# A change to a kernel

A Trainium2 kernel in raw Bass. Each change is traced through the code before it is run; then its result is given, and at the end why.

## The inputs

From the reference program:

~~~python
kernel_name = 'mk_conv_preact_d4_conv_nchw128_c5f77c'
~~~

The reference program's inputs, by name, type and shape:

~~~text
x: float32 [8, 128, 56, 56]
L0_conv_W_qkv: float32 [128, 384]
L0_conv_b_qkv: float32 [384]
L0_conv_lepe_w: float32 [128, 1, 3, 3]
L0_conv_lepe_b: float32 [128]
L0_conv_W_o: float32 [128, 128]
L0_conv_b_o: float32 [128]
L1_conv_gamma: float32 [128]
L1_conv_beta: float32 [128]
L1_conv_w_in: float32 [256, 128]
L1_conv_b_in: float32 [256]
L1_conv_w_ih: float32 [512, 256]
L1_conv_b_ih: float32 [512]
L1_conv_w_hh: float32 [512, 512]
L1_conv_b_hh: float32 [512]
L1_conv_w_out: float32 [128, 512]
L1_conv_b_out: float32 [128]
L2_conv_w3: float32 [128, 128, 3, 3]
L2_conv_w1: float32 [128, 128]
L2_conv_b: float32 [128, 128]
L3_conv_w1: float32 [128, 128, 3, 3]
L3_conv_w2: float32 [128, 128, 3, 3]
L3_conv_gamma1: float32 [128]
L3_conv_beta1: float32 [128]
L3_conv_mean1: float32 [128]
L3_conv_var1: float32 [128]
L3_conv_gamma2: float32 [128]
L3_conv_beta2: float32 [128]
L3_conv_mean2: float32 [128]
L3_conv_var2: float32 [128]
~~~

## The kernel

This version passes the check below. Parts that the changes do not touch are left out, as marked.

~~~python
import concourse.bass as bass
from concourse import mybir
from contextlib import ExitStack
F32 = mybir.dt.float32
F32R = mybir.dt.float32r
U32 = mybir.dt.uint32
ACT = mybir.ActivationFunctionType
ALU = mybir.AluOpType
AXX = mybir.AxisListType.X
B, C, H, W = 8, 128, 56, 56
HW = H * W
ROWS = 8
# ... lines 13 to 44 left out
def rsqrt_vector(e, r, v, tmp, done, d0):
# ... lines 46 to 48 left out
    e.tensor_tensor(tmp, v, r, ALU.mult).then_inc(done, 1)
    e.wait_ge(done, d0 + 2)
    e.tensor_tensor(tmp, tmp, r, ALU.mult).then_inc(done, 1)
    e.wait_ge(done, d0 + 3)
    e.tensor_scalar(tmp, tmp, -0.5, 1.5, ALU.mult, ALU.add).then_inc(done, 1)
    e.wait_ge(done, d0 + 4)
    e.tensor_tensor(r, r, tmp, ALU.mult).then_inc(done, 1)
    e.wait_ge(done, d0 + 5)
def rnn(nc, mk, a, X, bank, A, Bb, gn_tensor, gn_vector, gn_scalar, x1_dram, g_dram, s_gd, s_mvw, passed):
    CH = 2 * COLS
    with ExitStack() as ctx:
        sb, _, sem = mk(ctx)
# ... lines 61 to 67 left out
        ones = sb("ones", [128, 1])
# ... lines 69 to 72 left out
        pin = [sb(f"w_in_{k}", [C, RIN], F32R) for k in ("hi", "lo")]
        pih = [sb(f"w_ih_{k}", [128, NI, RH], F32R) for k in ("hi", "lo")]
        pout = [sb(f"w_out_{k}", [128, NH, C], F32R) for k in ("hi", "lo")]
        xa = sb("xa", [C, 2, COLS])
        xp = [sb(f"xa_{k}", [C, 2, 2, COLS], F32R) for k in ("hi", "lo")]
        tz = sb("tz", [128, 2, NI, CH])
        inp = sb("inp", [128, NI, CH])
        ip = [sb(f"inp_{k}", [128, 2, NI, CH], F32R) for k in ("hi", "lo")]
        h = sb("h", [128, 4, NH, COLS])
        hp = [sb(f"h_{k}", [128, 4, NH, COLS], F32R) for k in ("hi", "lo")]
# ... lines 83 to 87 left out
        s_w = sem("rnn_weights_loaded")
# ... lines 89 to 96 left out
        s_wh, s_ws = sem("weights_hi_ready"), sem("weights_split")
        s_st = sem("x2_piece_stats")
        x2s = sb("x2_stats", [C, B * NBLK * 6])
        s_y, s_yd = sem("y_product"), sem("y_added")
        s_seed, s_mid = sem("start_states"), sem("mid_state_saved")
# ... lines 102 to 149 left out
        def tensor_pair(pe, P, I, q, y=None, more=True, save=False, seeded=None):
# ... lines 151 to 163 left out
        def pre_tanh(act, I, q):
            act.wait_ge(s_pre, I + 3)
            act.wait_ge(s_inp, I + 1)
            for i in range(NI):
                act.activation(tz[:, q, i, :], bank[4 + q][:, i * CH:(i + 1) * CH], ACT.Tanh, bias=b_in[:, i:i + 1])\
                    .then_inc(s_tz, 1)
        def save_gates(act, k, q):
            act.wait_ge(s_gw[q], k * 16 + 16)
            for m in range(NH):
                act.wait_ge(s_gt, (k * 2 + q) * NH + m + 1)
                act.activation(gst[:, q, m, :], bank[m][:, 0:CH], ACT.Copy).then_inc(s_gs, 1)
        def state(act, P, q, tt, Y):
            if Y is not None:
                act.wait_ge(s_sp, Y * 2 + tt + 1)
            for m in range(NH):
                act.wait_ge(s_g, P * 8 + tt * 4 + m + 17)
                act.activation(h[:, 2 * q + tt, m, :], bank[m][:, tt * COLS:(tt + 1) * COLS], ACT.Tanh,
                               bias=bg[:, 0, m:m + 1]).then_inc(s_h, 1)
        def scalar_pair(act, P, I, q, Y=None, more=True, kept=False):
# ... lines 183 to 185 left out
            if kept:
                act.wait_ge(s_mid, 1)
# ... lines 188 to 198 left out
        def normalise(dve, I, q, tok):
            dve.wait_ge(s_xa, I + 1)
            dve.tensor_tensor(xa[:], xcols(tok), A2[:].rearrange("p n s -> p (n s)").unsqueeze(1)
                              .to_broadcast([C, 2, COLS]), ALU.mult).then_inc(s_xm, 1)
            dve.wait_ge(s_xm, I * 3 + 1)
            dve.tensor_tensor(xa[:], xa[:], B2[:].rearrange("p n s -> p (n s)").unsqueeze(1)
                              .to_broadcast([C, 2, COLS]), ALU.add).then_inc(s_xm, 1)
# ... lines 206 to 225 left out
        def vector_pair(dve, P, I, q, tok, y=None, more=2):
# ... lines 227 to 232 left out
        def restore_gates(dve, P, k, q, first=False):
            dve.wait_ge(s_gl[q], k * 16 + 16)
            for m in range(NH):
                dve.wait_ge(s_h, P * 8 + m + 1)
                if first:
# ... lines 238 to 301 left out
        def piece_stats(dve, n, nth, piece, Y0):
            dve.wait_ge(s_yd, nth * (STAT // 2) + (Y0 + STAT // 2 + 2))
            passed(dve)
            dve.bn_stats(x2s[:, bass.ds((n * NBLK + piece) * 6, 6)],
                         X[:, bass.ds(n * HW + piece * STAT, HW)].rearrange("p (s l) -> p s l", l=L)[:, :, 0:STAT])\
                .then_inc(s_st, 1)
# ... lines 308 to 311 left out
        def first_vector(dve):
# ... lines 313 to 323 left out
            with dve.Fori(1, NBLK - W7 - 1) as nth:
                with dve.Fori(0, RS) as r:
                    body(nth * RS + r + WB, True, True)
                    piece_stats(dve, r, nth - 1, nth + (W7 - 1), 0)
                piece_stats(dve, RS, nth - 1, nth + (W7 - 1), 0)
# ... lines 329 to 334 left out
        def second_vector(dve):
            def body(k, first=False):
                P = k * 2 + PM
                restore_gates(dve, P, k, 0, first)
                add_y(dve, P - 1 - PW, 1, L - 2 if first else k * 4 - 2)
# ... lines 340 to 355 left out
            dve.wait_ge(s_st, B * NBLK)
            passed(dve)
        def again_vector(dve, P0, I0, Y0, st0):
# ... lines 359 to 380 left out
            dve.wait_ge(s_st, st0 + B * NBLK)
# ... lines 382 to 385 left out
        with nc.Block() as block:
            @block.sync
            def _(sp):
                for dst, src in ((w_in[:], a["w_in"]), (w_ih[:], a["w_ih"]), (w_hh[:], a["w_hh"]), (w_out[:], a["w_out"]),
                                 (vecs[:, 0:1], a["gamma"]), (vecs[:, 1:2], a["beta"]), (vecs[:, 2:3], a["b_out"]),
                                 (b_in[:], a["b_in"]), (bg[:, 0, :], a["b_ih"]), (bg[:, 1, :], a["b_hh"])):
                    sp.dma_start(dst, src, allow_slow_non_contiguous=True).then_inc(s_w, 16)
# ... lines 393 to 410 left out
                with sp.If(bad > 0):
                    with sp.Fori(0, SEG - 1) as r:
                        sp.wait_ge(s_yd, r * PM + PM + 2)
                        passed(sp)
                        sp.wait_ge(s_st, r * (B * NBLK) + B * NBLK)
# ... lines 416 to 419 left out
            def _(pool):
# ... lines 421 to 428 left out
                pool.memset(ones[:], 1.0).then_inc(s_verp, 1)
                pool.wait_ge(s_w, 16 * NWL)
                for n, (w, parts) in enumerate(((w_in, pin), (w_ih, pih), (w_out, pout))):
                    pool.wait_ge(s_wh, n + 1)
                    pool.tensor_tensor(parts[1][:], w[:], parts[0][:].bitcast(F32), ALU.subtract).then_inc(s_ws, 1)
                pool.wait_ge(s_h, 4 + NH * WARM)
                pool.tensor_copy(mid[:], h[:, 3]).then_inc(s_mid, 1)
# ... lines 436 to 442 left out
            def _(act):
                gn_scalar(act, 0)
                act.wait_ge(s_w, 16 * NWL)
                for w, parts in ((w_in, pin), (w_ih, pih), (w_out, pout)):
                    act.activation(parts[0][:], w[:], ACT.Copy).then_inc(s_wh, 1)
# ... lines 448 to 459 left out
            def _(dve):
# ... lines 461 to 463 left out
                dve.wait_ge(s_w, 16 * NWL)
# ... lines 465 to 469 left out
                link(dve.tensor_tensor(e1[:], A[:], mvi[:, :, 0], ALU.mult))
                link(dve.tensor_tensor(e1[:], e1[:], Bb[:], ALU.add))
                link(dve.tensor_reduce(mu[:, 0:1], e1[:], AXX, ALU.add))
                link(dve.tensor_scalar(mu[:, 0:1], mu[:, 0:1], 1.0 / B, None, ALU.mult))
                link(dve.tensor_scalar(e1[:], e1[:], mu[:, 0:1], None, ALU.subtract))
                link(dve.tensor_tensor(e1[:], e1[:], e1[:], ALU.mult))
                link(dve.tensor_tensor(e2[:], A[:], A[:], ALU.mult))
                link(dve.tensor_tensor(e2[:], e2[:], mvi[:, :, 1], ALU.mult))
                link(dve.tensor_tensor(e2[:], e2[:], e1[:], ALU.add))
                link(dve.tensor_reduce(mu[:, 1:2], e2[:], AXX, ALU.add))
                link(dve.tensor_scalar(mu[:, 1:2], mu[:, 1:2], 1.0 / B, BN_EPS, ALU.mult, ALU.add))
# ... lines 481 to 483 left out
                link(dve.tensor_tensor(mu[:, 2:3], mu[:, 2:3], vecs[:, 0:1], ALU.mult))
                link(dve.tensor_scalar(e1[:], A[:], mu[:, 2:3], None, ALU.mult))
                link(dve.tensor_scalar(e2[:], Bb[:], mu[:, 0:1], mu[:, 2:3], ALU.subtract, ALU.mult))
                link(dve.tensor_scalar(e2[:], e2[:], vecs[:, 1:2], None, ALU.add))
                link(dve.tensor_copy(A2[:], e1[:].unsqueeze(2).to_broadcast([C, B, SEG])))
                link(dve.tensor_copy(B2[:], e2[:].unsqueeze(2).to_broadcast([C, B, SEG])))
# ... lines 490 to 496 left out
                dve.wait_ge(s_mid, 1)
# ... lines 498 to 500 left out
                dve.tensor_tensor(d, d, d, ALU.mult).then_inc(s_ver, 1)
# ... lines 502 to 517 left out
                        dve.tensor_copy(h[:, 3, :, 1:COLS], start[:, :, 0:COLS - 1]).then_inc(s_seed, 1)
                        dve.wait_ge(s_seed, r * 3 + 8)
                        dve.memset(hs[:, 3, :, :, 0:1], 0.0).then_inc(s_seed, 1)
                        dve.wait_ge(s_rel, r * 16 + 16)
                        again_vector(dve, r * PM + PA, r * PM + PM, r * PM + PM, r * (B * NBLK) + B * NBLK)
                for n in range(B):
                    dve.bn_aggr(mvi[:, n, :], x2s[:, n * NBLK * 6:(n + 1) * NBLK * 6]).then_inc(s_mvw, 1)
            @block.tensor
            def _(pe):
                gn_tensor(pe, 0)
                pe.wait_ge(s_w, 16 * NWL)
                pe.wait_ge(s_ws, 3)
                first_tensor(pe)
                second_tensor(pe)
                pe.wait_ge(s_ver, 4)
                pe.wait_ge(s_verp, 1)
                pe.matmul(bank[0][0:1, 0:1], okc[:, 0:1], ones[:], start=True, stop=True).then_inc(s_verp, 1)
                pe.wait_ge(s_flag, 1)
                bad = pe.value_load(flag[0:1, 0:1], min_val=0, max_val=1)
                with pe.If(bad > 0):
                    with pe.Fori(0, SEG - 1) as r:
                        again_tensor(pe, r * PM + PA, r * PM + PM, r * PM + PM, r * 3 + 9)
def split_product(pe, ps, w, x, first, last):
    pe.matmul(ps, w[0], x[0], start=first, stop=False)
    pe.matmul(ps, w[0], x[1], start=False, stop=False)
    return pe.matmul(ps, w[1], x[0], start=False, stop=last)
BORDERS = 4
def zero_border(e, pad, done):
    for edge in (0, H + 1):
        e.memset(pad[:, :, edge, :].bitcast(F32), 0.0).then_inc(done, 1)
    for edge in (0, W + 1):
        e.memset(pad[:, :, 1:1 + H, edge:edge + 1].bitcast(F32), 0.0).then_inc(done, 1)
RB = 14
NRB = H // RB
TW = W // 2
PART = RB * W
PROD = RB * TW
VROWS = RB + 2
VLEN = VROWS * TW
POINTS = (0, 3, 1, 2)
SLOT = {j: i for i, j in enumerate(POINTS)}
ORDER = (1, 2, 0, 3)
def split_points(dve, raw, tmp, u_hi, u_lo, done, d0):
    w = raw.rearrange("p (y x) c -> p y x c", y=3)
    even, both = tmp[:, 0:384].rearrange("p (y c) -> p y c", y=3), tmp[:, 384:1152].rearrange("p (y e c) -> p y e c", y=3, e=2)
    hi, lo = (u[:].rearrange("p (y s) c -> p y s c", y=3) for u in (u_hi, u_lo))
    dve.tensor_tensor(even, w[:, :, 0, :], w[:, :, 2, :], ALU.add).then_inc(done, 1)
    dve.wait_ge(done, d0 + 1)
    dve.tensor_scalar(even, even, 0.5, None, ALU.mult).then_inc(done, 1)
    dve.wait_ge(done, d0 + 2)
    for e, half in enumerate((0.5, -0.5)):
        dve.scalar_tensor_tensor(both[:, :, e, :], w[:, :, 1, :], half, even, ALU.mult, ALU.add).then_inc(done, 1)
    dve.tensor_copy(hi[:, :, 0:2, :], w[:, :, 0:3:2, :]).then_inc(done, 1)
    dve.wait_ge(done, d0 + 4)
    dve.tensor_copy(hi[:, :, 2:4, :], both).then_inc(done, 1)
    dve.wait_ge(done, d0 + 6)
    dve.tensor_tensor(lo[:, :, 0:2, :], w[:, :, 0:3:2, :], hi[:, :, 0:2, :].bitcast(F32), ALU.subtract).then_inc(done, 1)
    dve.tensor_tensor(lo[:, :, 2:4, :], both, hi[:, :, 2:4, :].bitcast(F32), ALU.subtract).then_inc(done, 1)
SPLIT_STEPS = 8
def masked_conv(nc, mk, a, X, bank, A, Bb, gn_tensor, gn_vector, gn_scalar, s_gd, s_bst, s_mvw, image_stats, passed):
    NQ = NRB * B
    with ExitStack() as ctx:
        sb, _, sem = mk(ctx)
        w3 = sb("w3", [C, 9, C])
        w1 = sb("w1", [C, C])
        on, off = sb("on_grid", [C, C]), sb("off_grid", [C, C])
        b2 = sb("b2", [C, C])
        bsum = sb("bsum", [C, 1])
        u_hi, u_lo = sb("u_hi", [C, 12, C], F32R), sb("u_lo", [C, 12, C], F32R)
# ... lines 587 to 599 stand in the diff
            return t[:, 2 * h:2 * h + 2, :]
        with nc.Block() as block:
            @block.sync
            def _(sp):
                for dst, src in ((w3[:], a["w3"]), (w1[:], a["w1"]), (on[:], a["on_grid"]), (off[:], a["off_grid"]),
                                 (b2[:], a["b2"])):
                    sp.dma_start(dst, src).then_inc(s_w, 16)
            @block.gpsimd
            def _(pool):
                def lo(q):
                    for h in range(2):
# ... lines 611 to 630 stand in the diff
                act.wait_ge(s_gd, 2 * GN_DVE)
                def z_block(n, b):
                    if n >= 2:
                        act.wait_ge(s_pt, 2 * NRB * (n - 1))
                    act.activation(z[:, n % 2, 1 + b * RB:1 + (b + 1) * RB, 1:1 + W],
                                   xrows(n * NRB + b).rearrange("p (r c) -> p r c", c=W), ACT.Identity,
                                   bias=Bb[:, n:n + 1], scale=A[:, n:n + 1]).then_inc(s_z, 1)
                def hi(q):
                    if q >= 3:
                        act.wait_ge(s_m, 4 * (q - 2))
# ... lines 641 to 652 stand in the diff
                z_block(0, 2)
# ... lines 654 to 663 stand in the diff
                        z_block(n + 1, b)
            @block.vector
            def _(dve):
                gn_vector(dve, 1)
                dve.wait_ge(s_w, 80)
                dve.tensor_tensor(w3[:], w3[:], on[:].unsqueeze(1).to_broadcast([C, 9, C]), ALU.mult).then_inc(s_wr, 1)
                dve.tensor_tensor(w1[:], w1[:], off[:], ALU.mult).then_inc(s_wr, 1)
                dve.wait_ge(s_wr, 2)
                dve.tensor_tensor(w3[:, 4, :], w3[:, 4, :], w1[:], ALU.add).then_inc(s_wr, 1)
                dve.tensor_reduce(bsum[:], b2[:], AXX, ALU.add).then_inc(s_wr, 1)
                dve.wait_ge(s_wr, 3)
                def points(q):
                    n, b = divmod(q, NRB)
                    dve.wait_ge(s_z, n * NRB + min(b + 1, NRB - 1) + 1)
                    src = z[:, n % 2]
                    d = [src[:, b * RB:b * RB + VROWS, k:k + W:2] for k in range(3)] + \
                        [src[:, b * RB:b * RB + VROWS, 3:3 + W - 1:2]]
                    t = [pts[:, s, :].rearrange("p (r t) -> p r t", t=TW) for s in range(4)]
                    if q:
                        dve.wait_ge(s_lo, 2 * q - 1)
                    dve.tensor_tensor(t[SLOT[0]], d[0], d[2], ALU.subtract)
                    dve.tensor_tensor(t[SLOT[3]], d[1], d[3], ALU.subtract).then_inc(s_pt, 1)
                    if q:
                        dve.wait_ge(s_lo, 2 * q)
                    dve.tensor_tensor(t[SLOT[1]], d[1], d[2], ALU.add)
# ... lines 689 to 711 stand in the diff
                        ins.then_inc(s_bst, 1)
                        image_stats(dve, n, n + B, stats)
                split_points(dve, w3[:], pts[:].rearrange("p s k -> p (s k)"), u_hi, u_lo, s_u, 0)
                dve.wait_ge(s_u, SPLIT_STEPS)
                points(0)
                points(1)
                for q in range(NQ):
                    if q:
                        last_output(q - 1)
# ... lines 721 to 730 stand in the diff
                gn_tensor(pe, 1)
                pe.wait_ge(s_u, SPLIT_STEPS)
# ... lines 733 to 740 stand in the diff
                            at = slice(dy * TW, dy * TW + PROD)
                            ins = split_product(pe, bank[4 * (q % 2) + j][:, 0:PROD], (u_hi[:, k, :], u_lo[:, k, :]),
                                                (v[:, q % 3, 0, SLOT[j], at], v[:, q % 3, 1, SLOT[j], at]), dy == 0, dy == 2)
                        ins.then_inc(s_m, 1)
def conv_pair(nc, mk, a, X, bank, A, Bb, gn_tensor, gn_vector, gn_scalar, xblk, passed, s_gd, out):
    NQ = 2 * NRB * B
    with ExitStack() as ctx:
        sb, _, sem = mk(ctx)
        bnv = sb("bnv", [C, 8])
        sv = sb("sv", [C, 2])
# ... lines 751 to 756 stand in the diff
        pts = sb("points", [C, 4, VLEN])
        v = sb("v_ring", [C, 3, 2, 4, VLEN], F32R)
        y = sb("y_ring", [C, 2, PART])
        s_w, s_z0 = sem("pair_weights_loaded"), sem("pair_pads_zero")
# ... lines 761 to 767 stand in the diff
               for i in range(2)]
        yp = [y[:, i].rearrange("p (k e) -> p k e", e=2) for i in range(2)]
        def block_of(q):
            n, r = divmod(q, 2 * NRB)
            return n, r // NRB, r % NRB
        def nth(q):
            n, _, b = block_of(q)
# ... lines 775 to 793 stand in the diff
            def _(pool):
                def zero(pad):
                    for edge in (0, H + 1):
                        pool.memset(pad[:, edge, :], 0.0).then_inc(s_z0, 1)
                    for edge in (0, W + 1):
                        pool.memset(pad[:, 1:1 + H, edge:edge + 1], 0.0).then_inc(s_z0, 1)
                def lo(q):
                    for h in range(2):
# ... lines 802 to 807 stand in the diff
                pool.wait_ge(s_u, 2 * SPLIT_STEPS)
                zero(mid)
                for q in range(2, NQ):
                    lo(q)
            @block.scalar
            def _(act):
                gn_scalar(act, 2)
                act.wait_ge(s_k, 1)
                act.activation(root[:], tmp[:], ACT.Sqrt).then_inc(s_kr, 1)
                act.wait_ge(s_gd, 3 * GN_DVE)
                def z_block(n, b):
                    if n:
                        act.wait_ge(s_pt, 2 * (2 * NRB * (n - 1) + NRB))
                    act.activation(z[:, 1 + b * RB:1 + (b + 1) * RB, 1:1 + W],
                                   xrows(n, b).rearrange("p (r c) -> p r c", c=W), ACT.Identity,
                                   bias=Bb[:, n:n + 1], scale=A[:, n:n + 1]).then_inc(s_z, 1)
                def hi(q):
                    if q >= 3:
                        act.wait_ge(s_m, 4 * (q - 2))
                    for h in range(2):
# ... lines 828 to 844 stand in the diff
                                       bias=tv[:, 0:1], scale=sv[:, 0:1]).then_inc(s_mid, 1)
                act.wait_ge(s_z0, BORDERS)
                z_block(0, 0)
                z_block(0, 1)
                z_block(0, 2)
                hi(0)
                z_block(0, 3)
                hi(1)
                act.wait_ge(s_k, 10)
                for q in range(NQ):
                    n, r = divmod(q, 2 * NRB)
                    if q == 1:
                        act.wait_ge(s_z0, 2 * BORDERS)
                    if q:
                        finish(q - 1)
                    first(q)
                    if q + 2 < NQ:
# ... lines 862 to 872 stand in the diff
                dve.tensor_tensor(sv[:], root[:], v4[:, :, 0], ALU.mult).then_inc(s_k, 1)
                dve.wait_ge(s_k, 7)
                dve.tensor_tensor(tmp[:], sv[:], v4[:, :, 2], ALU.mult).then_inc(s_k, 1)
                dve.wait_ge(s_k, 8)
# ... lines 877 to 882 stand in the diff
                    dve.wait_ge(ready, n * NRB + min(b + 1, NRB - 1) + 1)
                    d = [src[:, b * RB:b * RB + VROWS, k:k + W:2] for k in range(3)] + \
                        [src[:, b * RB:b * RB + VROWS, 3:3 + W - 1:2]]
                    t = [pts[:, s, :].rearrange("p (r t) -> p r t", t=TW) for s in range(4)]
                    if q:
                        dve.wait_ge(s_lo, 2 * q - 1)
                    dve.tensor_tensor(t[SLOT[0]], d[0], d[2], ALU.subtract)
                    dve.tensor_tensor(t[SLOT[3]], d[1], d[3], ALU.subtract).then_inc(s_pt, 1)
                    if q:
                        dve.wait_ge(s_lo, 2 * q)
                    dve.tensor_tensor(t[SLOT[1]], d[1], d[2], ALU.add)
                    dve.tensor_tensor(t[SLOT[2]], d[2], d[1], ALU.subtract).then_inc(s_pt, 1)
# ... lines 895 to 939 stand in the diff
                    if q == NRB:
# ... lines 941 to 948 stand in the diff
                            at = slice(dy * TW, dy * TW + PROD)
                            ins = split_product(pe, bank[4 * (q % 2) + j][:, 0:PROD], (u[i][0][:, k, :], u[i][1][:, k, :]),
                                                (v[:, q % 3, 0, SLOT[j], at], v[:, q % 3, 1, SLOT[j], at]), dy == 0, dy == 2)
                        ins.then_inc(s_m, 1)
def program(nc, a, out, last_stage=4):
    root = ExitStack()
    with root:
        def mk(ctx):
            def sb(n, s, d=F32):
                return ctx.enter_context(nc.sbuf_tensor(n, s, d))
            def ps(n, s, d=F32):
                return ctx.enter_context(nc.psum_tensor(n, s, d))
            def sem(n):
                return ctx.enter_context(nc.semaphore(n))
            return sb, ps, sem
        sb, psm, sem = mk(root)
        x_in = a["x"].rearrange("n c h w -> n c (h w)")
        x1_dram = nc.dram_tensor("x1_backup", [B, C, HW], F32, kind="Internal").ap()
        g_dram = nc.dram_tensor("first_gates", [PW, 128, NH * 2 * COLS], F32, kind="Internal").ap()
        v_img = nc.dram_tensor("v_padded", [C, H + 2, W + 2], F32, kind="Internal").ap()
        v_dram = nc.dram_tensor("v_windows", [B * P2, W2, C], F32, kind="Internal").ap()
        s_root = sem("groupnorm_root")
        s_passed = sem("waits_passed")
        s_w4 = sem("group_matrix_loaded")
        X = sb("X", [C, B * HW + L])
        bank = [psm(f"bank{i}", [128, 512]) for i in range(8)]
        t = {k: sb(k, [C, B]) for k in ("gn_gm", "gn_d", "gn_v")}
        t["group4"] = sb("group4", [C, C])
        mv = sb("mv", [C, B, 2])
        A = sb("A", [C, B])
        Bb = sb("Bb", [C, B])
        bn = sb("bn", [C, NBLK, 6])
        mv1 = sb("mv1", [C, 2])
        gm, gd, gv, group4 = t["gn_gm"], t["gn_d"], t["gn_v"], t["group4"]
        s_gd = sem("groupnorm_vector")
        s_gp = sem("groupnorm_tensor")
        s_mv1 = sem("image_aggregated")
        s_bst = sem("block_stats")
        s_mvw = sem("image_stats")
        def passed(e):
            e.sem_inc(s_passed, 1)
        def gn_tensor(e, g):
            e.wait_ge(s_mvw, B * (g + 1))
            e.wait_ge(s_w4, 16)
            e.matmul(bank[7][:, 0:B], group4[:], mv[:, :, 0], start=True, stop=True).then_inc(s_gp, 1)
            e.wait_ge(s_gd, GN_DVE * g + 4)
            e.matmul(bank[7][:, 0:B], group4[:], gv[:], start=True, stop=True).then_inc(s_gp, 1)
        def gn_vector(e, g):
            d0 = GN_DVE * g
            e.wait_ge(s_mvw, B * (g + 1))
            e.wait_ge(s_gp, GN_PE * g + 1)
            e.tensor_copy(gm[:], bank[7][:, 0:B]).then_inc(s_gd, 1)
            e.wait_ge(s_gd, d0 + 1)
            e.tensor_tensor(gd[:], mv[:, :, 0], gm[:], ALU.subtract).then_inc(s_gd, 1)
            e.wait_ge(s_gd, d0 + 2)
            e.tensor_tensor(gv[:], gd[:], gd[:], ALU.mult).then_inc(s_gd, 1)
            e.wait_ge(s_gd, d0 + 3)
            e.tensor_tensor(gv[:], gv[:], mv[:, :, 1], ALU.add).then_inc(s_gd, 1)
            e.wait_ge(s_gp, GN_PE * g + 2)
            e.tensor_scalar(gv[:], bank[7][:, 0:B], GN_EPS, None, ALU.add).then_inc(s_gd, 1)
            e.wait_ge(s_root, g + 1)
            rsqrt_vector(e, A[:], gv[:], gd[:], s_gd, d0 + 5)
            e.scalar_tensor_tensor(Bb[:], gm[:], -1.0, A[:], ALU.mult, ALU.mult).then_inc(s_gd, 1)
            e.wait_ge(s_gd, d0 + 11)
        def gn_scalar(e, g):
            e.wait_ge(s_gd, GN_DVE * g + 5)
            e.activation(A[:], gv[:], ACT.Sqrt).then_inc(s_root, 1)
        def image_stats(e, n, done, stats=bn):
# ... lines 1017 to 1020 left out
            e.tensor_copy(mv[:, bass.ds(n, 1), :], mv1[:].unsqueeze(1)).then_inc(s_mvw, 1)
        def xblk(n, b):
            return X[:, bass.ds(n * HW + b * BLK, BLK)]
        with ExitStack() as c0:
# ... lines 1025 to 1031 left out
            s_w = sem("weights_loaded")
# ... lines 1033 to 1040 left out
            s_wp, s_ws = sem("window_sums_product"), sem("window_sums_ready")
# ... lines 1042 to 1065 left out
            ident = sb("ident", [C, C])
# ... lines 1067 to 1109 left out
            def input_mean(dve, m):
# ... lines 1111 to 1116 left out
                dve.scalar_tensor_tensor(iv, it, it, mi[:, 1:2], ALU.mult, ALU.add).then_inc(s_id, 1)
# ... lines 1118 to 1126 left out
            def input_scale(dve, m):
# ... lines 1128 to 1130 left out
                dve.scalar_tensor_tensor(it, im, -1.0, ir, ALU.mult, ALU.mult).then_inc(s_id, 1)
                dve.tensor_copy(A[:, bass.ds(m, 1)], ir).then_inc(s_id, 1)
# ... lines 1133 to 1141 left out
            with nc.Block() as block:
                @block.sync
                def _(sp):
                    sp.dma_start(group4[:], a["group4"]).then_inc(s_w4, 16)
                    sp.dma_start(X[:, 0:HW], x_in[0]).then_inc(s_ldx[0], 16)
                    for dst, src in ((w_qkv[:], a["w_qkv"]), (w_o[:], a["w_o"]), (lw[:], a["lepe_w"]),
# ... lines 1148 to 1150 left out
                                     (ident[:], a["ident"]),
                                     (vec[:, 5:6], a["b_q"])):
                        sp.dma_start(dst, src, allow_slow_non_contiguous=True).then_inc(s_w, 16)
# ... lines 1154 to 1224 left out
                def _(pool):
                    zero_border(pool, vpad[:].unsqueeze(1), s_padz)
# ... lines 1227 to 1237 left out
                    with pool.Fori(0, B) as n:
# ... lines 1239 to 1248 left out
                        def norm_first(w, par):
                            for i, pairs in enumerate((slice(0, 2), slice(2, 3))):
# ... lines 1251 to 1253 left out
                                pool.tensor_tensor(Pr[:, par, pairs, :], Pr[:, par, pairs, :],
                                                   rden[:, par, pairs].unsqueeze(2).to_broadcast([C, k, KEYS]), ALU.mult)\
# ... lines 1256 to 1269 left out
                def _(act):
                    def evac_act(act, n, b):
# ... lines 1272 to 1274 left out
                        for i in range(2):
                            ins = act.activation(qT[:, b * NWIN:(b + 1) * NWIN, i * W2:(i + 1) * W2],
                                                 bank[4 * par][:, 0:BLK].rearrange("p (w k) -> p w k", k=W2), ACT.Identity,
                                                 bias=bq[:, i:i + 1], scale=eoq[:, i:i + 1])
# ... lines 1279 to 1281 left out
                        act.activation(vst[:, par, 0:3, :], bank[4 * par + 3][:, 0:384].rearrange("p (i c) -> p i c", c=C),
                                       ACT.Copy)
                        act.activation(vst[0:64, par, 3, :], bank[4 * par + 3][0:64, 384:512], ACT.Copy).then_inc(s_V, 1)
# ... lines 1285 to 1287 left out
                    with act.Fori(0, B) as n:
                        act.wait_ge(s_id, n * IN_DVE + IN_DVE)
                        act.wait_ge(s_O, n * P2 + 3)
                        for b in range(NBLK):
# ... lines 1292 to 1295 left out
                            act.activation(xb[:, b % 2, :].rearrange("p (w r c) -> p w r c", r=ROWS, c=WIN), xw,
                                           ACT.Identity, bias=Bb[:, bass.ds(n, 1)], scale=A[:, bass.ds(n, 1)])\
# ... lines 1298 to 1301 left out
                        def exps(w, par):
                            if not isinstance(w, int):
                                act.wait_ge(s_T, n * P2 + w)
                            for j in range(PAIRS):
                                act.wait_ge(s_mx, (n * P2 + w) * PAIRS + j + 2)
                                act.activation(Pr[:, par, j, :], bank[j][:, 0:KEYS], ACT.Exp,
                                               bias=nmx[:, par, j:j + 1], accum_out=den[:, par, j:j + 1])\
                                    .then_inc(s_ex, 1)
                        def turned(w, par):
                            act.wait_ge(s_T, n * P2 + w + 2)
                            act.wait_ge(s_O, n * P2 + w + 2)
                            for i in range(2):
                                act.activation(PT[:, par, i * 512:(i + 1) * 512], bank[4 + i][:], ACT.Copy)\
# ... lines 1315 to 1319 left out
                        for b in range(2):
                            act.wait_ge(s_lp, n * NBLK + b + 2)
                            act.activation(by_row(lp[:, b, :]), bank[7 - b][:, 0:BLK], ACT.Copy).then_inc(s_le, 1)
# ... lines 1323 to 1340 left out
                def _(dve):
# ... lines 1342 to 1345 left out
                    dve.wait_ge(s_w, 16 * NW)
                    dve.tensor_scalar(eoq[:], eo[:], QSCALE, None, ALU.mult).then_inc(s_cst, 1)
                    dve.tensor_scalar(b64[:], vec[:, 0:2], float(W2), None, ALU.mult).then_inc(s_cst, 1)
                    dve.tensor_tensor(w_tap[:], eye[:].unsqueeze(1).to_broadcast([STACK, 3 * STRIPS, STRIP]),
                                      lw[:].unsqueeze(2).to_broadcast([STACK, 3 * STRIPS, STRIP]), ALU.mult).then_inc(s_cst, 1)
                    dve.wait_ge(s_cst, 1)
                    dve.tensor_scalar(bq[:], eoq[:], vec[:, 5:6], None, ALU.mult).then_inc(s_bq, 1)
# ... lines 1353 to 1360 left out
                    def image(n, more):
# ... lines 1362 to 1375 left out
                        for i, sums in enumerate((qs, ks)):
                            dve.wait_ge(s_wp, n * 2 + 2)
                            dve.tensor_scalar(sums[:], bank[0][:, i * P2:(i + 1) * P2], b64[:, i:i + 1], None, ALU.add)\
                                .then_inc(s_ws, 1)
                        dve.wait_ge(s_lg, n + 1)
                        dve.tensor_scalar(lg[:], bank[1][0:P2, 0:P2], QSCALE / (W2 * W2), None, ALU.mult).then_inc(s_tk, 1)
# ... lines 1382 to 1405 left out
                        def second(w):
                            dve.wait_ge(s_om, n * P2 + w + 1)
                            at = slice(w % NWIN * W2, (w % NWIN + 1) * W2)
                            dve.scalar_tensor_tensor(oT[:, w // NWIN % 2, at], bank[6][:, W2:2 * W2], eo[:, 1:2],
                                                     oh[:], ALU.mult, ALU.add).then_inc(s_o, 1)
                        def attended(w):
# ... lines 1412 to 1416 left out
                            dve.scalar_tensor_tensor(oh[:], bank[6][:, 0:W2], eo[:, 0:1], lp[:, w // NWIN % 2, at],
                                                     ALU.mult, ALU.add).then_inc(s_om, 1)
# ... lines 1419 to 1439 left out
                        for w in range(P2):
# ... lines 1441 to 1448 left out
                            dve.tensor_scalar(Pr[:, par, 3, :], Pr[:, par, 3, :], rden[:, par, 3:4], None, ALU.mult)\
# ... lines 1450 to 1462 left out
                def _(pe):
# ... lines 1464 to 1470 left out
                    def image(n, more):
# ... lines 1472 to 1524 left out
                        pe.wait_ge(s_ws, n * 2 + 2)
# ... lines 1526 to 1536 left out
                        def turn(w, par):
                            pe.wait_ge(s_nF, (n * P2 + w) * 2 + 1)
                            pe.wait_ge(s_Tc, (n * P2 + w) * 2 + 1)
                            for j in range(PAIRS):
# ... lines 1541 to 1544 left out
                                for c in range(2):
                                    ins = pe.transpose(bank[4 + j // 2][:, (j % 2 * 2 + c) * C:(j % 2 * 2 + c + 1) * C],
                                                       Pr[:, par, j, c * C:(c + 1) * C], ident[:])
# ... lines 1548 to 1595 left out
        if last_stage > 1:
            rnn(nc, mk, {**a, "_mv": mv}, X, bank, A, Bb, gn_tensor, gn_vector, gn_scalar, x1_dram, g_dram, s_gd, s_mvw, passed)
        if last_stage > 2:
            masked_conv(nc, mk, a, X, bank, A, Bb, gn_tensor, gn_vector, gn_scalar, s_gd, s_bst, s_mvw, image_stats, passed)
        if last_stage > 3:
            conv_pair(nc, mk, a, X, bank, A, Bb, gn_tensor, gn_vector, gn_scalar, xblk, passed, s_gd, out)
        else:
            with nc.semaphore("stored") as s_st, nc.Block() as block:
                @block.sync
                def _(sp):
                    sp.dma_start(out.rearrange("n c h w -> c n (h w)"),
                                 X[:, 0:B * HW].rearrange("p (n k) -> p n k", n=B)).then_inc(s_st, 16)
                    sp.wait_ge(s_st, 16)
LAST_STAGE = 4
def kernel(**inputs):
# ... lines 1611 to 1618 left out
    laid = {
# ... lines 1620 to 1640 left out
        "c1": i["L3_conv_w1"].transpose(1, 2, 3, 0).reshape(128, 9, 128),
        "c2": i["L3_conv_w2"].transpose(1, 2, 3, 0).reshape(128, 9, 128),
# ... lines 1643 to 1646 left out
        "ident": np.eye(128, dtype=np.float32),
# ... lines 1648 to 1652 left out
        "ones": np.full((128, 1), one),
# ... lines 1654 to 1664 left out
~~~

## The check

Each version is built for the chip and then run in the instruction-level simulator with its race detector on. The run must end, and the outputs must be finite and agree with the reference within bounds. A version can fail by a data race, a semaphore race, a deadlock, NaN or inf, wrong values, a read of memory that it has not written, or a refusal by the build. The simulator fills memory that was never written with NaN and refuses most reads of bytes that still belong to an earlier tile.

## Change 1, to the kernel above

~~~diff
--- before.py
+++ after.py
@@ -587,13 +587,11 @@
         z = sb("z_pads", [C, 2, H + 2, W + 2])
         pts = sb("conv_points", [C, 4, VLEN])
         v = sb("conv_v_ring", [C, 3, 2, 4, VLEN], F32R)
-        y = sb("conv_y_ring", [C, 2, PART])
         stats = sb("part_stats", [C, 2 * NRB, 6])
         s_w, s_wr, s_u = sem("conv_weights_loaded"), sem("conv_weights_masked"), sem("conv_points_split")
         s_z0, s_z = sem("pad_zero"), sem("conv_z_ready")
         s_pt, s_hi, s_lo = sem("conv_points_ready"), sem("conv_points_hi_ready"), sem("conv_points_lo_ready")
-        s_m, s_s1, s_e, s_x = sem("conv_products_ready"), sem("conv_first_product_copied"), sem("conv_outputs_formed"), sem("conv_x_added")
-        yp = [y[:, i].rearrange("p (k e) -> p k e", e=2) for i in range(2)]
+        s_m, s_e = sem("conv_products_ready"), sem("conv_outputs_added")
         def xrows(q):
             return X[:, q * PART:(q + 1) * PART]
         def halves(t, h):
@@ -611,20 +609,13 @@
                         pool.wait_ge(s_hi, 2 * q + h + 1)
                         pool.tensor_tensor(halves(v[:, q % 3, 1], h), halves(pts, h),
                                            halves(v[:, q % 3, 0], h).bitcast(F32), ALU.subtract).then_inc(s_lo, 1)
-                def add_x(q):
-                    pool.wait_ge(s_e, 4 * q + 4)
-                    pool.tensor_tensor(xrows(q), y[:, q % 2], xrows(q), ALU.add).then_inc(s_x, 1)
                 for u in range(2):
                     for edge in (0, H + 1):
                         pool.memset(z[:, u, edge, :], 0.0).then_inc(s_z0, 1)
                     for edge in (0, W + 1):
                         pool.memset(z[:, u, 1:1 + H, edge:edge + 1], 0.0).then_inc(s_z0, 1)
-                lo(0)
-                lo(1)
                 for q in range(NQ):
-                    if q + 2 < NQ:
-                        lo(q + 2)
-                    add_x(q)
+                    lo(q)
             @block.scalar
             def _(act):
                 gn_scalar(act, 1)
@@ -641,12 +632,6 @@
                     for h in range(2):
                         act.wait_ge(s_pt, 2 * q + h + 1)
                         act.activation(halves(v[:, q % 3, 0], h), halves(pts, h), ACT.Copy).then_inc(s_hi, 1)
-                def first(q):
-                    act.wait_ge(s_m, 4 * q + 1)
-                    if q >= 2:
-                        act.wait_ge(s_x, q - 1)
-                    act.activation(yp[q % 2][:, :, 1], bank[4 * (q % 2) + 1][:, 0:PROD], ACT.Identity, bias=bsum[:])\
-                        .then_inc(s_s1, 1)
                 act.wait_ge(s_z0, 2 * BORDERS)
                 z_block(0, 0)
                 z_block(0, 1)
@@ -654,10 +639,8 @@
                 hi(0)
                 z_block(0, 3)
                 hi(1)
-                act.wait_ge(s_wr, 4)
                 for q in range(NQ):
                     n, b = divmod(q, NRB)
-                    first(q)
                     if q + 2 < NQ:
                         hi(q + 2)
                     if n + 1 < B:
@@ -689,23 +672,27 @@
                     dve.tensor_tensor(t[SLOT[2]], d[2], d[1], ALU.subtract).then_inc(s_pt, 1)
                 def outputs(q):
                     ps = [bank[4 * (q % 2) + j][:, 0:PROD] for j in range(4)]
-                    e, o_ = yp[q % 2][:, :, 0], yp[q % 2][:, :, 1]
-                    dve.wait_ge(s_s1, q + 1)
+                    e, o_ = (xrows(q).rearrange("p (k e) -> p k e", e=2)[:, :, i] for i in range(2))
+                    dve.wait_ge(s_m, 4 * q + 1)
+                    dve.scalar_tensor_tensor(o_, ps[1], bsum[:], o_, ALU.add, ALU.add).then_inc(s_e, 1)
+                    dve.scalar_tensor_tensor(e, ps[1], bsum[:], e, ALU.add, ALU.add).then_inc(s_e, 1)
                     dve.wait_ge(s_m, 4 * q + 2)
-                    dve.tensor_tensor(e, ps[2], o_, ALU.add).then_inc(s_e, 1)
+                    dve.wait_ge(s_e, 6 * q + 1)
                     dve.scalar_tensor_tensor(o_, ps[2], -1.0, o_, ALU.mult, ALU.add).then_inc(s_e, 1)
+                    dve.wait_ge(s_e, 6 * q + 2)
+                    dve.tensor_tensor(e, ps[2], e, ALU.add).then_inc(s_e, 1)
                     dve.wait_ge(s_m, 4 * q + 3)
-                    dve.wait_ge(s_e, 4 * q + 1)
+                    dve.wait_ge(s_e, 6 * q + 4)
                     dve.tensor_tensor(e, ps[0], e, ALU.add).then_inc(s_e, 1)
                 def last_output(q):
-                    o_ = yp[q % 2][:, :, 1]
+                    o_ = xrows(q).rearrange("p (k e) -> p k e", e=2)[:, :, 1]
                     dve.wait_ge(s_m, 4 * q + 4)
-                    dve.wait_ge(s_e, 4 * q + 3)
+                    dve.wait_ge(s_e, 6 * q + 5)
                     dve.scalar_tensor_tensor(o_, bank[4 * (q % 2) + 3][:, 0:PROD], -1.0, o_, ALU.mult, ALU.add)\
                         .then_inc(s_e, 1)
                 def part_stats(q):
                     n, b = divmod(q, NRB)
-                    dve.wait_ge(s_x, q + 1)
+                    dve.wait_ge(s_e, 6 * q + 6)
                     for h in range(2):
                         ins = dve.bn_stats(stats[:, 2 * b + h, :], X[:, q * PART + h * PROD:q * PART + (h + 1) * PROD])
                     if b == NRB - 1:
@@ -721,10 +708,9 @@
                     if q + 2 < NQ:
                         points(q + 2)
                     outputs(q)
-                    if q >= 2:
-                        part_stats(q - 2)
+                    if q:
+                        part_stats(q - 1)
                 last_output(NQ - 1)
-                part_stats(NQ - 2)
                 part_stats(NQ - 1)
             @block.tensor
             def _(pe):
@@ -733,8 +719,7 @@
                 for q in range(NQ):
                     pe.wait_ge(s_lo, 2 * q + 2)
                     if q >= 2:
-                        pe.wait_ge(s_s1, q - 1)
-                        pe.wait_ge(s_e, 4 * (q - 1))
+                        pe.wait_ge(s_e, 6 * (q - 1))
                     for j in ORDER:
                         for dy in range(3):
                             k = dy * 4 + SLOT[j]
@@ -751,6 +736,7 @@
         tv = sb("tv", [C, 2])
         tb = sb("tb", [C, B])
         root, tmp = sb("root", [C, 2]), sb("tmp", [C, 2])
+        ones, diag = sb("ones_square", [C, C]), sb("scale_diagonal", [C, C])
         u = [[sb(f"u{i}_{k}", [C, 12, C], F32R) for k in ("hi", "lo")] for i in (1, 2)]
         z = sb("z_pad", [C, H + 2, W + 2])
         mid = sb("mid_pad", [C, H + 2, W + 2])
@@ -761,7 +747,8 @@
         s_k, s_kr, s_u = sem("pair_bn_steps"), sem("pair_bn_root"), sem("pair_points_split")
         s_z, s_pt, s_hi, s_lo = sem("z_ready"), sem("points_ready"), sem("points_hi_ready"), sem("points_lo_ready")
         s_m, s_s1, s_e = sem("products_ready"), sem("first_product_copied"), sem("outputs_formed")
-        s_mid, s_sc, s_f, s_st = sem("mid_ready"), sem("output_scaled"), sem("x_added"), sem("stored")
+        s_mid, s_f, s_st = sem("mid_ready"), sem("x_added"), sem("stored")
+        s_dg, s_sr, s_ws = sem("scale_diagonal_ready"), sem("scale_row_product"), sem("second_weights_scaled")
         o = out.rearrange("n c h w -> n c (h w)")
         v4 = bnv[:].rearrange("p (j q) -> p j q", j=2)
         raw = [mid[:].rearrange("p r c -> p (r c)")[:, i * 1152:(i + 1) * 1152].rearrange("p (k c) -> p k c", k=9)
@@ -775,19 +762,22 @@
             return n * NRB + b
         def xrows(n, b):
             return X[:, n * HW + b * PART:n * HW + (b + 1) * PART]
+        def formed(q):
+            n, i, b = block_of(q)
+            return n * 10 * NRB + (4 * NRB + 6 * b if i else 4 * b)
         def halves(t, h):
             return t[:, 2 * h:2 * h + 2, :]
         with nc.Block() as block:
             @block.sync
             def _(sp):
-                for dst, src in ((raw[0], a["c1"]), (raw[1], a["c2"])) + tuple(
+                for dst, src in ((raw[0], a["c1"]), (raw[1], a["c2"]), (diag[:], a["ident"])) + tuple(
                         (bnv[:, i:i + 1], a[k]) for i, k in enumerate(("g1", "h1", "m1", "v1", "g2", "h2", "m2", "v2"))):
                     sp.dma_start(dst, src, allow_slow_non_contiguous=True).then_inc(s_w, 16)
                 for n in range(B - 1):
-                    sp.wait_ge(s_f, 2 * NRB * (n + 1))
+                    sp.wait_ge(s_f, NRB * (n + 1))
                     sp.dma_start(o[n], X[:, n * HW:(n + 1) * HW]).then_inc(s_st, 16)
                 for b in range(NRB):
-                    sp.wait_ge(s_f, 2 * (NRB * (B - 1) + b + 1))
+                    sp.wait_ge(s_f, NRB * (B - 1) + b + 1)
                     sp.dma_start(o[B - 1][:, b * PART:(b + 1) * PART], xrows(B - 1, b)).then_inc(s_st, 16)
                 sp.wait_ge(s_st, 16 * (B - 1 + NRB))
             @block.gpsimd
@@ -802,6 +792,7 @@
                         pool.wait_ge(s_hi, 2 * q + h + 1)
                         pool.tensor_tensor(halves(v[:, q % 3, 1], h), halves(pts, h),
                                            halves(v[:, q % 3, 0], h).bitcast(F32), ALU.subtract).then_inc(s_lo, 1)
+                pool.memset(ones[:], 1.0).then_inc(s_dg, 1)
                 zero(z)
                 lo(0)
                 lo(1)
@@ -828,17 +819,19 @@
                         act.wait_ge(s_pt, 2 * q + h + 1)
                         act.activation(halves(v[:, q % 3, 0], h), halves(pts, h), ACT.Copy).then_inc(s_hi, 1)
                 def first(q):
-                    act.wait_ge(s_m, 4 * q + 1)
                     if q >= 2 and block_of(q - 2)[1]:
-                        act.wait_ge(s_f, 2 * nth(q - 2) + 2)
-                    act.activation(yp[q % 2][:, :, 1], bank[4 * (q % 2) + 1][:, 0:PROD], ACT.Copy).then_inc(s_s1, 1)
+                        act.wait_ge(s_f, nth(q - 2) + 1)
+                    n, i, b = block_of(q)
+                    if i:
+                        act.activation(y[:, q % 2], xrows(n, b), ACT.Identity, bias=tb[:, n:n + 1], scale=A[:, n:n + 1])\
+                            .then_inc(s_s1, 1)
+                    else:
+                        act.wait_ge(s_m, 4 * q + 1)
+                        act.activation(yp[q % 2][:, :, 1], bank[4 * (q % 2) + 1][:, 0:PROD], ACT.Copy).then_inc(s_s1, 1)
                 def finish(q):
                     n, i, b = block_of(q)
-                    act.wait_ge(s_e, 4 * q + 4)
-                    if i:
-                        act.activation(y[:, q % 2], y[:, q % 2], ACT.Identity, bias=tb[:, n:n + 1], scale=sv[:, 1:2])\
-                            .then_inc(s_sc, 1)
-                    else:
+                    if not i:
+                        act.wait_ge(s_e, formed(q) + 4)
                         act.wait_ge(s_pt, 4 * NRB * n)
                         act.activation(mid[:, 1 + b * RB:1 + (b + 1) * RB, 1:1 + W],
                                        y[:, q % 2].rearrange("p (r c) -> p r c", c=W), ACT.Relu,
@@ -862,11 +855,10 @@
                         hi(q + 2)
                     if 3 <= r < 3 + NRB and n + 1 < B:
                         z_block(n + 1, r - 3)
-                finish(NQ - 1)
             @block.vector
             def _(dve):
                 gn_vector(dve, 2)
-                dve.wait_ge(s_w, 160)
+                dve.wait_ge(s_w, 176)
                 dve.tensor_scalar(tmp[:], v4[:, :, 3], BN_EPS, None, ALU.add).then_inc(s_k, 1)
                 dve.wait_ge(s_kr, 1)
                 rsqrt_vector(dve, root[:], tmp[:], sv[:], s_k, 1)
@@ -877,6 +869,7 @@
                 dve.tensor_tensor(tv[:], v4[:, :, 1], tmp[:], ALU.subtract).then_inc(s_k, 1)
                 dve.wait_ge(s_k, 9)
                 dve.tensor_scalar(tb[:], Bb[:], tv[:, 1:2], None, ALU.add).then_inc(s_k, 1)
+                dve.tensor_scalar(diag[:], diag[:], sv[:, 1:2], None, ALU.mult).then_inc(s_dg, 1)
                 def points(q):
                     n, i, b = block_of(q)
                     src, ready = ((z, s_z), (mid, s_mid))[i]
@@ -895,45 +888,58 @@
                 def outputs(q):
                     ps = [bank[4 * (q % 2) + j][:, 0:PROD] for j in range(4)]
                     e, o_ = yp[q % 2][:, :, 0], yp[q % 2][:, :, 1]
+                    e0 = formed(q)
                     dve.wait_ge(s_s1, q + 1)
-                    dve.wait_ge(s_m, 4 * q + 2)
-                    dve.tensor_tensor(e, ps[2], o_, ALU.add).then_inc(s_e, 1)
-                    dve.scalar_tensor_tensor(o_, ps[2], -1.0, o_, ALU.mult, ALU.add).then_inc(s_e, 1)
+                    if block_of(q)[1]:
+                        dve.wait_ge(s_m, 4 * q + 1)
+                        dve.tensor_tensor(o_, ps[1], o_, ALU.add).then_inc(s_e, 1)
+                        dve.tensor_tensor(e, ps[1], e, ALU.add).then_inc(s_e, 1)
+                        dve.wait_ge(s_m, 4 * q + 2)
+                        dve.wait_ge(s_e, e0 + 1)
+                        dve.scalar_tensor_tensor(o_, ps[2], -1.0, o_, ALU.mult, ALU.add).then_inc(s_e, 1)
+                        dve.wait_ge(s_e, e0 + 2)
+                        dve.tensor_tensor(e, ps[2], e, ALU.add).then_inc(s_e, 1)
+                    else:
+                        dve.wait_ge(s_m, 4 * q + 2)
+                        dve.tensor_tensor(e, ps[2], o_, ALU.add).then_inc(s_e, 1)
+                        dve.scalar_tensor_tensor(o_, ps[2], -1.0, o_, ALU.mult, ALU.add).then_inc(s_e, 1)
                     dve.wait_ge(s_m, 4 * q + 3)
-                    dve.wait_ge(s_e, 4 * q + 1)
+                    dve.wait_ge(s_e, formed(q + 1) - 2)
                     dve.tensor_tensor(e, ps[0], e, ALU.add).then_inc(s_e, 1)
                 def last_output(q):
                     o_ = yp[q % 2][:, :, 1]
                     dve.wait_ge(s_m, 4 * q + 4)
-                    dve.wait_ge(s_e, 4 * q + 3)
+                    dve.wait_ge(s_e, formed(q + 1) - 1)
                     dve.scalar_tensor_tensor(o_, bank[4 * (q % 2) + 3][:, 0:PROD], -1.0, o_, ALU.mult, ALU.add)\
                         .then_inc(s_e, 1)
                 def add_x(q):
                     n, _, b = block_of(q)
-                    dve.wait_ge(s_sc, nth(q) + 1)
-                    dve.scalar_tensor_tensor(y[:, q % 2], xrows(n, b), A[:, n:n + 1], y[:, q % 2], ALU.mult, ALU.add)\
-                        .then_inc(s_f, 1)
-                    dve.wait_ge(s_f, 2 * nth(q) + 1)
+                    dve.wait_ge(s_e, formed(q + 1))
                     dve.scalar_tensor_tensor(xrows(n, b), y[:, q % 2], 0.0, xrows(n, b), ALU.max, ALU.add).then_inc(s_f, 1)
                 split_points(dve, raw[0], pts[:].rearrange("p s k -> p (s k)"), u[0][0], u[0][1], s_u, 0)
                 dve.wait_ge(s_u, SPLIT_STEPS)
                 points(0)
                 points(1)
+                dve.wait_ge(s_sr, 1)
+                dve.tensor_tensor(raw[1], raw[1], bank[6][:, 0:C].unsqueeze(1).to_broadcast([C, 9, C]), ALU.mult)\
+                    .then_inc(s_ws, 1)
+                dve.wait_ge(s_ws, 1)
                 split_points(dve, raw[1], raw[0].rearrange("p k c -> p (k c)"), u[1][0], u[1][1], s_u, SPLIT_STEPS)
                 for q in range(NQ):
                     if q:
                         last_output(q - 1)
-                    if q >= 2 and block_of(q - 2)[1]:
-                        add_x(q - 2)
+                        if block_of(q - 1)[1]:
+                            add_x(q - 1)
                     if q + 2 < NQ:
                         points(q + 2)
                     outputs(q)
                 last_output(NQ - 1)
-                add_x(NQ - 2)
                 add_x(NQ - 1)
             @block.tensor
             def _(pe):
                 gn_tensor(pe, 2)
+                pe.wait_ge(s_dg, 2)
+                pe.matmul(bank[6][:, 0:C], ones[:], diag[:], start=True, stop=True).then_inc(s_sr, 1)
                 pe.wait_ge(s_u, SPLIT_STEPS)
                 for q in range(NQ):
                     i = block_of(q)[1]
@@ -941,8 +947,7 @@
                         pe.wait_ge(s_u, 2 * SPLIT_STEPS)
                     pe.wait_ge(s_lo, 2 * q + 2)
                     if q >= 2:
-                        pe.wait_ge(s_s1, q - 1)
-                        pe.wait_ge(s_e, 4 * (q - 1))
+                        pe.wait_ge(s_e, formed(q - 1))
                     for j in ORDER:
                         for dy in range(3):
                             k = dy * 4 + SLOT[j]
~~~

### Trace

1. Hunks in order.
   - masked_conv declarations: `conv_y_ring`, `s_s1` and `s_x` go; `s_e` is renamed.
   - Pool: `add_x` goes, leaving `lo(q)` alone.
   - ACT: `first` and the wait `s_wr >= 4` go.
   - DVE: `outputs` and `last_output` accumulate in X, with six `s_e` steps per block. `part_stats` waits on `s_e` and lags by one block.
   - PE: the wait becomes `6 * (q - 1)`.
   - conv_pair declarations: `ones_square`, `scale_diagonal`, `s_dg`, `s_sr`, `s_ws` and `formed` are added; `s_sc` goes.
   - sync: an eleventh load and halved `s_f` counts. Pool: a memset of `ones`.
   - ACT: `first(q)` for i=1 writes the scaled x into `y`; `finish` handles i=0 only.
   - DVE: `diag` is scaled, `raw[1]` is multiplied by `bank[6]`, and i=1 has six steps. `add_x` is one step.
   - PE: a matmul into `bank[6]`, and a `formed(q - 1)` wait.

2. masked_conv values. The old even result was ps1+bsum+ps2+ps0+x, and the odd one ps1+bsum-ps2-ps3+x. The new steps are: o += ps1+bsum (1), e += ps1+bsum (2), o -= ps2 (3, waits 6q+1), e += ps2 (4, waits 6q+2), e += ps0 (5, waits 6q+4), o -= ps3 (6, waits 6q+5). The sums agree. ORDER = (1, 2, 0, 3) makes `s_m` 4q+1, +2, +3, +4 stand for banks 1, 2, 0, 3, as used.

3. Is `bsum` ready for DVE? It is the fourth `s_wr` step, and DVE waits only for 3. DVE then waits for `s_u` increments of instructions behind it. The VectorE queue is strict FIFO, and `points` already publishes an un-incremented subtract through the next one's `s_pt`. `dve.wait_ge(s_u, SPLIT_STEPS)` covers the read, which comes much later.

4. Can the X write meet the ACT read in `z_block`? `outputs(q)` writes `xrows(q)`. `points(q)`, earlier on DVE, waits for `s_z >= n * NRB + min(b + 1, 3) + 1`, which includes block b. Later z blocks read other rows. It is closed by that `s_z` wait.

5. PE bank reuse: q=2 waits 6, q=3 waits 12, q=31 waits 180. Each means block q-2 has had its `last_output`. Removing the ACT reader of bank 1 removes the need for `s_s1`. Progress: at iteration 2 DVE needs PE block 1, which needs `s_lo` 4 and no step of iteration 2. ACT `hi(4)` needs `s_m` 8, blocks 0 and 1. `part_stats(q-1)` waits 6q, reached by `last_output(q-1)` just before. No cycle appears.

6. conv_pair counts. `formed`: q=0..3 give 0, 4, 8, 12; q=4..7 give 16, 22, 28, 34; q=8 gives 40; q=64 gives 320. For i=0 the ps0 step waits e0+2, for i=1 e0+4; `last_output` waits e0+3 or e0+5. All match the emitted increments. `s_f`: `nth(4)+1` = 1 and `first(6)` waits for it; `add_x(4)` runs in DVE iteration 5, so it is reachable. The store of image 0 waits `s_f` 4, after four `add_x`. Loads: 3+8 = 11, times 16 = 176.

7. Values in i=1: `y` = A·x + tb, the products carry scale sv1 inside the weights, then max(y, 0)+x. The matmul gives out[m, n] = sum over k of ones[k, m]·diag[k, n] = sv1[n], a row broadcast over partitions, and `c2` has the output channel last. The algebra holds. `diag` comes from the identity load, and `sv` is covered by `s_k` 7. PE waits `s_dg` 2, the total of both increments. The multiply has one PSUM input and one SBUF input, legal on VectorE.

8. Space in conv_pair. Large tensors per partition: X 100352 plus a tail L·4, u 24576, pads 26912, points 7168, v 43008, y 6272: 208288 plus the tail. Small ones: root group4 512, gm/gd/gv 96, mv 64, A/Bb 64, bn 168 (taking NBLK as 7), mv1 8; stage bnv 32, sv 8, tv 8, tb 32, root/tmp 16. That gives 209296; with the new 1024, 210320. The Trainium skill gives about 208 KiB, leaving about 2,500 for the tail. L is defined in left-out lines; `(s l)` with 448 samples (56·8) per piece suggests 196, that is 784 bytes. It appears to fit.

9. Who else uses `bank[6]`? The main loop uses `bank[4 * (q % 2) + j]`, so block q=1 writes bank 6 with j=2, its second product group. DVE reads bank 6 in
   `dve.tensor_tensor(raw[1], raw[1], bank[6][:, 0:C]...)`, after `points(0)` and `points(1)`. Does anything make PE q=1 wait for that read?
   - `pe.wait_ge(s_u, SPLIT_STEPS)`: 8 comes from the first split, before `points(0)`.
   - The `2 * SPLIT_STEPS` wait applies only at q == NRB = 4.
   - `pe.wait_ge(s_lo, 4)`: this needs `lo(1)`. Pool issues `lo(1)` before its own wait for 16 on `s_u`. It needs `s_hi` 4, from ACT `hi(1)`, which needs `s_pt` 4, from `points(1)`. That increment is on a DVE instruction in front of the multiply, so it says nothing of the multiply.
   - `if q >= 2: pe.wait_ge(s_e, formed(q - 1))`: skipped at q=1.
   - `s_ws` is waited on by DVE alone; `s_sr` orders PE before DVE only.
   No chain orders the read before the write.

10. Could `hi(1)` be held back otherwise? ACT waits for `s_k` 10 after `hi(1)`, and that count is reached before the diagonal is scaled. `z_block(0, 3)` is ACT work on z. Neither depends on the bank 6 read. The groupnorm read of bank 7 precedes `points` on DVE and is thus ordered; the new bank 6 read falls on the other side of `points(1)`.

11. In time, the multiply is likely to start straight after `points(1)`, while `lo(1)` still needs ACT and Pool passes, so values may well come out right. Still, the q=1 matmul and the multiply touch the same bank and columns with no order between them. The Trainium skill asks for semaphore guards on PSUM by bank and quadrant, since nothing arbitrates there.

12. Other new accesses: the full-row ACT write of `y` at q=4 follows `finish(2)` through `s_mid` 3, which `points(5)` waits for, and the `s_pt` waits of `hi(5)`; at q=6 it follows `s_f` 1. ACT reads `xrows` before `add_x` writes them, through `s_s1`. These hold.

13. The forecast: masked_conv should go through, and the counts of conv_pair agree. The fault on every schedule is the missing order between DVE's read of `bank[6]` and PE's q=1, j=2 write there. The race detector should report a PSUM data race; the doubt is whether it flags accesses that sit apart in time.

Verdict before the run: it fails with a data race (chance of passing: 10 in 100).

### Result

The version failed with a data race.

~~~text
PsumBankConflict: PSUM bank conflict (core 0): PE WRITE(bank6) and the earlier DVE READ(bank6) both use PSUM bank 6, partitions 0-31, and nothing orders them: the earlier instruction is DVE instruction #5635 and engine PE is only synchronized with DVE instructions through #5634.
Prior Instruction I-19109 : DVE TensorTensor wait:S[scale_row_product]>=1 out=[dt.float32@mid_pad_set+1152:[[3364, 128], [1, 1152]]] in=[dt.float32@mid_pad_set+1152:[[3364, 128], [1, 1152]], dt.float32@bank6_set:[[512, 128], [0, 9], [1, 128]]] op=AluOpType.mult  update:S[second_weights_scaled]++1
Current Instruction I-20478 :  PE Matmult out=[dt.float32@bank6_set:[[512, 128], [1, 392]]] in=[dt.float32r@v_ring_set+4928:[[10752, 128], [1, 392]], dt.float32r@u1_hi_set+384:[[1536, 128], [1, 128]]] start_tensor_calc=True stop_tensor_calc=False tile_size=(128, 128) tile_position=(0, 0) 
~~~

## Trying a fix

Step 9 found it: instruction #5635 (I-19109) is the `raw[1]` multiply that reads bank6, and the last DVE instruction PE is synchronized with, #5634, is the end of `points(1)`. I-20478, with 392 columns, is PE's q=1, j=2 product. PE must wait for `s_ws`.

~~~diff
--- before.py
+++ after.py
@@ -949,4 +949,6 @@
                     if q >= 2:
                         pe.wait_ge(s_e, formed(q - 1))
+                    elif q == 1:
+                        pe.wait_ge(s_ws, 1)
                     for j in ORDER:
                         for dy in range(3):
~~~

The multiply increments `s_ws` itself, so the q=1 products now follow its read of bank 6. That multiply needs only `s_sr` and the two `points` calls, none of which needs a q=1 product, so no cycle arises. Later blocks follow on the PE queue. `s_ws` has one increment, so its count is exact. No space is added. What remains is the risk of a fault in the image loop that this message hid. Chance of passing: 88 in 100.

The patched version passed the check.

The pass confirms that PE's wait on `s_ws` closes the reported conflict and that no second fault stood behind it in the simulator; the patched version was not run on a chip. It cures the fault. The wait stands before the whole of q=1, so the j=1 product in bank 5 waits too, although the conflict does not ask for that. Apart from this fault, a count of 4 in `dve.wait_ge(s_wr, 3)` would cover `bsum` directly; the check did not need it.

## Why change 1 failed

The deciding rule is in the message and the Trainium skill's PSUM page: two engines on one bank and quadrant need an order, and the hardware does not arbitrate. Before the change, DVE read bank 6 in this stage only inside the loop, where PE's waits on `s_e` covered its reuse.

On a chip an overlap would raise a collision error, and the read could return wrong scales. `hi(1)` and `lo(1)` stand between `points(1)` and the q=1 products, but they do not wait for the multiply, so nothing guarantees that the two accesses stay apart (not run).

The trace in hindsight. Step 9 decided it. The result settles the doubt in step 13: the checker does flag accesses that may lie apart in time.

Step 3 rested on queue order and a later wait, with no wait on the fourth `s_wr` increment; the patched version keeps this, and the check did not object. Step 8 rested on guesses for NBLK and L; the version was built and simulated, so space sufficed. Step 11's likely timing is not shown by any run.

To carry over. When a change borrows a PSUM bank for a one-off product before a loop, find the first loop trip that writes that bank and check that a wait on the writing engine, at that trip or earlier, covers the other engine's read of the borrowed result itself, and not only the instruction before it.
